# A change to a kernel

A Trainium2 kernel in raw Bass. Each change is traced through the code before it is run; then its result is given, and at the end why.

## The inputs

From the reference program:

~~~python
kernel_name = 'mk_flamingo_gated_d1_seqx_r8_f01f62'
~~~

The reference program's inputs, by name, type and shape:

~~~text
x: float32 [4, 256, 256]
fside_BxS2xS2_0: float32 [4, 256, 256]
ctx_1024: float32 [4, 256, 128]
g_xattn: float32 [1]
g_ffn: float32 [1]
L0_ffn_expert_wealth: float32 [8]
L0_ffn_conf_W: float32 [8, 256]
L0_ffn_conf_b: float32 [8]
L0_ffn_base_gate: float32 [256, 896]
L0_ffn_base_up: float32 [256, 896]
L0_ffn_base_down: float32 [896, 256]
L0_ffn_gate_A: float32 [8, 256, 64]
L0_ffn_gate_B: float32 [8, 64, 896]
L0_ffn_up_A: float32 [8, 256, 64]
L0_ffn_up_B: float32 [8, 64, 896]
L0_ffn_down_A: float32 [8, 896, 64]
L0_ffn_down_B: float32 [8, 64, 256]
~~~

## The kernel

This version passes the check below. Parts that the changes do not touch are left out, as marked.

~~~python
from contextlib import ExitStack
import concourse.bass as bass
from concourse import mybir
ALU = mybir.AluOpType
ACT = mybir.ActivationFunctionType
F32 = mybir.dt.float32
F32R = mybir.dt.float32r
I32 = mybir.dt.int32
U32 = mybir.dt.uint32
BF16 = mybir.dt.bfloat16
AX_X = mybir.AxisListType.X
P = 128
# ... lines 13 to 17 left out
GE = 2
def pair_tiles(pairs, groups):
    return (pairs + groups * (P - 1)) // P
def products_of(m):
    def split_product(outs, hi, lo, whi, wlo, first, last):
        n = len(outs)
        for i in range(n):
            m.matmul(outs[i], hi, whi[i], start=first, stop=False, skip_group_check=True)
        for i in range(n):
            m.matmul(outs[i], hi, wlo[i], start=False, stop=False, skip_group_check=True)
        for i in range(n):
            ins = m.matmul(outs[i], lo, whi[i], start=False, stop=last, skip_group_check=True)
        return ins
    return split_product
def build(nc, x, fside, ctxw, g_xattn, g_ffn, wealth, conf_W, conf_b,
          base_gate, base_up, base_down, gate_A, gate_B, up_A, up_B, down_A, down_B, xn, gun, yg, out):
    NB, S, H = x.shape
    I2 = ctxw.shape[2]
    E, _, R = gate_A.shape
    I = base_gate.shape[1]
    ER = E * R
    SCALING = 16.0 / 64.0
    TB = S // P
    NT = NB * TB
    HC, EC, IC = H // P, ER // P, I // P
    IH = I // 2
    K = 2
    NG = K * NT
    PAIRS = NG * P
    G = E // GE
    GR = GE * R
    PT = pair_tiles(PAIRS, G)
# ... lines 50 to 53 left out
    with stack:
        def sem(name):
            return stack.enter_context(nc.semaphore(name))
# ... lines 57 to 66 left out
        WdA_hi = sb("WdA_hi", [P, IC, G, GR], F32R)
        WdA_lo = sb("WdA_lo", [P, IC, G, GR], F32R)
# ... lines 69 to 78 left out
        pair_share = sb("pair_share", [P, PT])
# ... lines 80 to 85 left out
        with part1:
# ... lines 87 to 127 left out
            ptile = s1("ptile", [P, NG])
            prow = s1("prow", [P, NG])
# ... lines 130 to 138 left out
            attile = s1("attile", [P, NG, PT])
            attrib = s1("attrib", [P, NG, 4, PT], BF16)
# ... lines 141 to 144 left out
            best = s1("best", [P, 2, NT])
            key = s1("key", [P, NT])
            tiebreak = s1("tiebreak", [P, E])
            dif = s1("dif", [P, NT])
            part = s1("part", [P, 3, NG], BF16)
            rest = s1("rest", [P, 2, NG])
            quant = ExitStack()
            with quant:
                q1 = sb("q1", [P, NB, 4, H], F32, quant)
# ... lines 154 to 159 left out
            with quant:
                x2T_hi = sb("x2T_hi", [P, NB, 4, H], F32R, quant)[:, :, 2:4, :]
# ... lines 162 to 165 left out
            with quant:
                atrow = sb("atrow", [P, NG, P], BF16, quant)
        part2 = ExitStack()
        with part2:
            def s2(name, shape, dt=F32):
                return sb(name, shape, dt, part2)
            xin = s2("xin", [P, H])
            xT_hi = s2("xT_hi", [P, HC, P], F32R)
            xT_lo = s2("xT_lo", [P, HC, P], F32R)
            xa = s2("xa", [P, 2, GE, R])
            xaT_hi = s2("xaT_hi", [P, 2, P], F32R)
            xaT_lo = s2("xaT_lo", [P, 2, P], F32R)
            Wd_hi = s2("Wd_hi", [P, IC, H + GR], F32R)
            Wd_lo = s2("Wd_lo", [P, IC, H + GR], F32R)
            gb = s2("gb", [P, I])
            hbuf = s2("hbuf", [P, I])
            hT_hi = s2("hT_hi", [P, IC, P], F32R)
            hT_lo = s2("hT_lo", [P, IC, P], F32R)
            zb = s2("zb", [P, GE, R])
            zT_hi = s2("zT_hi", [P, P], F32R)
            zT_lo = s2("zT_lo", [P, P], F32R)
            yb = s2("yb", [P, 2, H])
# ... lines 188 to 195 left out
        with psum:
            pG = ps("pG", [P, 2, 512], F32, psum)
            pU = ps("pU", [P, 2, 512], F32, psum)
            pT = ps("pT", [P, 2, 512], F32, psum)
            pY = ps("pY", [P, 512], F32, psum)
# ... lines 201 to 222 left out
        s_conf, s_resid, s_wlo2 = sem("s_conf"), sem("s_resid"), sem("s_wlo2")
        s_logit, s_sig, s_dif, s_share = sem("s_logit"), sem("s_sig"), sem("s_dif"), sem("s_share")
        s_zero, s_warm, s_rounder = sem("s_zero"), sem("s_warm"), sem("s_rounder")
        s_before, s_onesb, s_iota = sem("s_before"), sem("s_onesb"), sem("s_iota")
        s_before0 = sem("s_before0")
        s_pickb, s_rank, s_atrow, s_attrib, s_sorted, s_plan = (sem("s_pickb"), sem("s_rank"), sem("s_atrow"), sem("s_attrib"),
                                                               sem("s_sorted"), sem("s_plan"))
        d_xin, d_y = sem("d_xin"), sem("d_y")
        d_bin = [sem("d_bin0"), sem("d_bin1")]
        s_gadd, s_uadd = sem("s_gadd"), sem("s_uadd")
        s_direct = sem("s_direct")
        s_xT, s_xhi, s_xlo = sem("s_xT"), sem("s_xhi"), sem("s_xlo")
        s_A, s_xac, s_xaT, s_xahi, s_xalo = sem("s_A"), sem("s_xac"), sem("s_xaT"), sem("s_xahi"), sem("s_xalo")
        s_g, s_u, s_silu, s_h = sem("s_g"), sem("s_u"), sem("s_silu"), sem("s_h")
        s_hT, s_hhi, s_hlo = sem("s_hT"), sem("s_hhi"), sem("s_hlo")
        s_Wd = sem("s_Wd")
        s_down, s_zc, s_zT, s_zhi, s_zlo, s_y, s_yc = (sem("s_down"), sem("s_zc"), sem("s_zT"), sem("s_zhi"), sem("s_zlo"),
                                                       sem("s_y"), sem("s_yc"))
        d_out, s_parts, s_pairs, s_dest1 = sem("d_out"), sem("s_parts"), sem("s_pairs"), sem("s_dest1")
        chunks = []
        def view(n):
            return raw[:, n % RING, :]
        def add(moves, hi, lo, width):
            chunks.append((moves, hi, lo, width))
        def add_rows(source, hi, lo):
            for i in range(2):
                cols = slice(i * IH, (i + 1) * IH)
                add([(view(len(chunks))[:, 0:IH], source[:, cols])], hi[:, cols], lo[:, cols], IH)
# ... lines 251 to 253 left out
        for c in range(HC):
            for gu, w in enumerate((gate_A, up_A)):
                add([(view(len(chunks)).rearrange("p (e r) -> p e r", e=E), w[:, c * P:(c + 1) * P, :].rearrange("e h r -> h e r"))],
                    WA_hi[:, c, gu].rearrange("p g r -> p (g r)"), WA_lo[:, c, gu].rearrange("p g r -> p (g r)"), ER)
        CH_A = len(chunks)
        for gu, w in enumerate((gate_B, up_B)):
            for g in range(G):
                add_rows(w[GE * g:GE * (g + 1)].rearrange("e r i -> (e r) i"), WB_hi[:, gu, g, :], WB_lo[:, gu, g, :])
        CH_B = len(chunks)
        for c in range(IC):
            add([(view(len(chunks)).rearrange("p (e r) -> p e r", e=E), down_A[:, c * P:(c + 1) * P, :].rearrange("e i r -> i e r"))],
                WdA_hi[:, c].rearrange("p g r -> p (g r)"), WdA_lo[:, c].rearrange("p g r -> p (g r)"), ER)
        CH_DA = len(chunks)
        for g in range(0, G, 2):
            add([(view(len(chunks)).rearrange("p (g h) -> p g h", g=2), down_B[GE * g:GE * (g + 2)].rearrange("(g a) r h -> (a r) g h", a=GE))],
                WdB_hi[:, g:g + 2, :].rearrange("p g h -> p (g h)"), WdB_lo[:, g:g + 2, :].rearrange("p g h -> p (g h)"), 2 * H)
        CH_1 = len(chunks)
        for c0 in range(0, IC, 2):
            c1 = min(c0 + 2, IC)
            w = (c1 - c0) * H
            add([(view(len(chunks))[:, 0:w].rearrange("p (c h) -> p c h", h=H),
                  base_down[c0 * P:c1 * P, :].rearrange("(c p) h -> p c h", p=P))],
                Wd_hi[:, c0:c1, 0:H], Wd_lo[:, c0:c1, 0:H], w)
# ... lines 277 to 280 left out
        PRE = NT - 2
# ... lines 282 to 287 left out
        def _(sp):
            xv = x.rearrange("b (j p) h -> p (b j) h", p=P)
            for b in range(NB):
                sp.dma_start(xs_all[:, 2 * b:2 * b + 2, :], xv[:, 2 * b:2 * b + 2, :]).then_inc(d_x[b], 16)
            for b in range(NB):
                sp.wait_ge(d_x[b], 16)
            for n, (moves, _, _, _) in enumerate(chunks):
                if n >= RING:
                    sp.wait_ge(s_wlo, min(n - RING + 1, CH_1))
                for dst, src in moves:
                    sp.dma_start(dst, src).then_inc(d_raw[n % RING], 16)
            ov = out.rearrange("b (j p) h -> b p j h", p=P)
            for b in range(NB):
                sp.wait_ge(s_resid, b + 1)
                sp.dma_start(ov[b], xs_all[:, TB * b:TB * (b + 1), :]).then_inc(d_out, 16)
            sp.wait_ge(d_out, 16 * NB)
            sp.wait_ge(d_y, 32 * PT)
        @block.gpsimd
        def _(pool):
            g = nc.gpsimd
            g.memset(ident[:, :], 0.0).then_inc(s_zero, 1)
            for i, value in enumerate((-0.5, 0.5)):
                g.memset(expo[:, i:i + 1], value).then_inc(s_expo, 1)
            for i, value in enumerate((ROUND, -ROUND)):
# ... lines 312 to 328 left out
            def split_lo(n):
                _, hi, lo, width = chunks[n]
                src = raw[:, n % RING, 0:width]
                if n >= CH_1:
                    src = src.rearrange("p (c h) -> p c h", h=H)
# ... lines 334 to 341 left out
            exponents = expo[:, :].unsqueeze(1).to_broadcast([P, HC, 2])
            def rstd_of(b):
                pool.wait_ge(s_var, b + 1)
                vs = mv[:, TB * b:TB * (b + 1), 1]
                g.tensor_scalar(vs, vs, LN_EPS, None, ALU.add).then_inc(s_eps, 1)
                pool.wait_ge(s_eps, b + 1)
                g.tensor_tensor(rstd[:, TB * b:TB * (b + 1)], vs, expo[:, 0:1].to_broadcast([P, TB]), ALU.pow).then_inc(s_rstd, 1)
            def roots(b):
                pool.wait_ge(s_ratio, b + 1)
                g.tensor_tensor(s_rs[:, b], ratio1[:, b, :].unsqueeze(2).to_broadcast([P, HC, 2]), exponents, ALU.pow).then_inc(s_srs, 1)
            def roots2(b):
                pool.wait_ge(s_ratio2, b + 1)
                g.tensor_tensor(s_rs2[:, b, :], ratio2[:, b:b + 1].to_broadcast([P, 2]), expo[:, :], ALU.pow).then_inc(s_srs2, 1)
            def rstd2_of(b):
                pool.wait_ge(s_var2, b + 1)
                vs = mv2[:, TB * b:TB * (b + 1), 1]
                g.tensor_scalar(vs, vs, LN_EPS, None, ALU.add).then_inc(s_eps2, 1)
                pool.wait_ge(s_eps2, b + 1)
                g.tensor_tensor(rstd2[:, TB * b:TB * (b + 1)], vs, expo[:, 0:1].to_broadcast([P, TB]), ALU.pow).then_inc(s_rstd2, 1)
# ... lines 361 to 387 left out
            def gather(j):
                if j:
                    pool.wait_ge(s_xT, j)
                g.indirect_dma_start(out=xin[:, :], out_offset=None, in_=xn,
                                     in_offset=bass.IndirectOffsetOnAxis(ap=tok[:, j:j + 1], axis=0)).then_inc(d_xin, 16)
            def gather_base(j):
                if j >= 3:
                    pool.wait_ge(s_gadd, j - 2)
                    pool.wait_ge(s_uadd, j - 2)
                g.indirect_dma_start(out=bin_[:, j % 2].rearrange("p a i -> p (a i)"), out_offset=None, in_=gun,
# ... lines 398 to 408 stand in the diff
                                     in_=yb[:, j % 2, :], in_offset=None, bounds_check=NB * S - 1, oob_is_err=False,
                                     compute_op=ALU.add).then_inc(d_y, 16)
            pool.wait_ge(s_plan, 1)
            pool.wait_ge(s_dest1, 1)
            pool.wait_ge(d_xn, 16 * NB)
            pool.wait_ge(s_share, 3)
            gather(0)
            gather(1)
            for i in range(3):
# ... lines 418 to 433 stand in the diff
            wv = fside.rearrange("b (j p) h -> p b j h", p=P)
            cv = ctxw.rearrange("b (j p) h -> p b j h", p=P)
            a.dma_start(gin[:, 0:1], g_xattn.rearrange("(a e) -> a e", a=1).to_broadcast([P, 1])).then_inc(d_gates, 16)
            a.dma_start(gin[:, 1:2], g_ffn.rearrange("(a e) -> a e", a=1).to_broadcast([P, 1])).then_inc(d_gates, 16)
            for b in range(NB):
                a.dma_start(q1[:, b, 2:4, :], wv[:, b]).then_inc(d_w[b], 16)
            def split(count, end=CH_1):
                for _ in range(count):
# ... lines 442 to 446 left out
                    if n >= CH_1:
                        src = src.rearrange("p (c h) -> p c h", h=H)
# ... lines 449 to 462 left out
            a.dma_start(rows[:, 0, :], conf_b.rearrange("(a e) -> a e", a=1).to_broadcast([P, E])).then_inc(d_small, 16)
            a.dma_start(rows[:, 1, :], wealth.rearrange("(a e) -> a e", a=1).to_broadcast([P, E])).then_inc(d_small, 16)
# ... lines 465 to 508 left out
            def unit_out(u):
                t, gu, i = unit_of(u)
                act.wait_ge(s_made, u + 1)
                k = u // 2
                if u == 0:
                    act.wait_ge(s_mm1, NB)
                if k >= 3 and i == 0:
                    act.wait_ge(d_bn[k % 3], 16 * (k // 3))
                a.copy(brow[:, k % 3, i * IH:(i + 1) * IH], unit_bank(u)[:, 0:IH]).then_inc(s_copied, 1)
                if i == 1:
                    act.wait_ge(s_copied, u + 1)
                    a.dma_start(gun[t * P:(t + 1) * P, gu * I:(gu + 1) * I], brow[:, k % 3, :]).then_inc(d_bn[k % 3], 16)
            def base_out(t):
                for u in range(4 * t, 4 * t + 4):
                    unit_out(u)
# ... lines 524 to 563 left out
            unit_out(0)
            split(1)
            unit_out(1)
            unit_out(2)
            scale2(3)
            unit_out(3)
            unit_out(4)
# ... lines 571 to 573 left out
            unit_out(5)
# ... lines 575 to 579 left out
            unit_out(6)
            unit_out(7)
            split(1)
            unit_out(8)
            split(1)
            unit_out(9)
            x2_hi(3)
            split(1)
            unit_out(10)
            resid(3)
            unit_out(11)
            split(3)
            act.wait_ge(s_logit, 1)
            a.activation(bids[:, :, :], bids[:, :, :], ACT.Sigmoid).then_inc(s_sig, 1)
            for u in range(12, 20):
                unit_out(u)
                split(1)
# ... lines 597 to 603 stand in the diff
            act.wait_ge(s_share, 3)
            def x_hi(j):
                act.wait_ge(s_xT, j + 1)
                if not (isinstance(j, int) and j == 0):
# ... lines 608 to 610 left out
                a.copy(xT_hi[:, :, :].rearrange("p c q -> p (c q)"), pX[:, 0:H]).then_inc(s_xhi, 1)
            def xa_hi(j, first=False):
                act.wait_ge(s_xaT, j + 1)
                if not first:
                    act.wait_ge(s_u, j)
                a.copy(xaT_hi[:, :, :].rearrange("p a q -> p (a q)"), pX[:, H:H + 2 * P]).then_inc(s_xahi, 1)
            def group(j):
                src = gid[0:1, j:j + 1] if isinstance(j, int) else gid[0:1, bass.ds(j, 1)]
                return act.value_load(src, min_val=0, max_val=G - 1)
            def down_A_group(j, i, g):
                if isinstance(j, int) and j == 0:
                    act.wait_ge(s_wlo, CH_DA)
                else:
                    act.wait_ge(s_down, j)
                to, w = ((Wd_hi, WdA_hi), (Wd_lo, WdA_lo))[i]
                a.copy(to[:, :, H:H + GR], w[:, :, bass.ds(g, 1), :].rearrange("p c a r -> p c (a r)")).then_inc(s_Wd, 1)
            def silu(j):
                act.wait_ge(s_gadd, j)
                a.activation(gb[:, :], gb[:, :], ACT.Silu).then_inc(s_silu, 1)
            def h_hi(j, first=False):
                act.wait_ge(s_hT, j + 1)
                if not first:
                    act.wait_ge(s_down, j)
                a.copy(hT_hi[:, :, :].rearrange("p c q -> p (c q)"),
                       pT[:, :, :].rearrange("p a q -> p (a q)")[:, 0:I]).then_inc(s_hhi, 1)
            def z_hi(j, first=False):
                act.wait_ge(s_zT, j + 1)
                if not first:
                    act.wait_ge(s_y, j)
                a.copy(zT_hi[:, :], pX[:, 0:P]).then_inc(s_zhi, 1)
            def tile(j, back2=True, back3=True, last=False):
                g = group(j - 1)
# ... lines 643 to 645 left out
                down_A_group(j - 1, 0, g)
                down_A_group(j - 1, 1, g)
                if not last:
                    x_hi(j + 1)
                silu(j)
# ... lines 651 to 657 stand in the diff
            x_hi(1)
            for i in range(3):
                act.wait_ge(d_bn[i], 16 * len(range(i, 2 * NT, 3)))
# ... lines 661 to 677 stand in the diff
            v = nc.vector
            chains = [0]
            s_chain = sem("s_chain")
            def link(ins):
# ... lines 682 to 692 left out
            def w_max(b):
                dve.wait_ge(s_wT, b + 1)
                v.tensor_reduce(amx[:, 1, b, :], A[4 + b][:, :].rearrange("p (c s) -> p c s", c=HC), AX_X, ALU.max,
# ... lines 696 to 699 left out
            def reciprocals(am, rc, low):
                link(v.tensor_scalar(rc, am, EPS, None, ALU.max))
                link(v.reciprocal(rc, rc))
                link(v.tensor_scalar(low, rc, EPS, EPS * EPS, ALU.mult, ALU.max))
            def x_norm(b):
                dve.wait_ge(s_rstd, b + 1)
                for t in range(TB * b, TB * (b + 1)):
                    v.tensor_scalar(q1[:, b, t % TB, :], xs_all[:, t, :], mv[:, t, 0:1], rstd[:, t:t + 1],
                                    ALU.subtract, ALU.mult).then_inc(s_xn, 1)
            def x_max(b):
                dve.wait_ge(s_xT1, b + 1)
                v.tensor_reduce(amx[:, 0, b, :], A[b][:, :].rearrange("p (c s) -> p c s", c=HC), AX_X, ALU.max,
                                apply_absolute_value=True).then_inc(s_xamax, 1)
            def quotient(b):
                dve.wait_ge(s_xamax, b + 1)
                for c in range(HC):
                    ins = v.tensor_scalar(ratio1[:, b, c:c + 1], amx[:, 0, b, c:c + 1], rc1[:, b, c:c + 1], low1[:, b, c:c + 1],
                                          ALU.mult, ALU.max)
                ins.then_inc(s_ratio, 1)
            def smooth(b):
# ... lines 720 to 722 left out
                for w in range(2):
                    qv = q1[:, b, 2 * w:2 * w + 2, :]
                    v.tensor_tensor(qv, qv, A[b][:, w * H:(w + 1) * H].unsqueeze(1).to_broadcast([P, 2, H]), ALU.mult).then_inc(s_smooth, 1)
                for w in range(2):
                    dve.wait_ge(s_smooth, 2 * b + 2)
                    v.tensor_reduce(A[b][:, 2 * w:2 * w + 2], q1[:, b, 2 * w:2 * w + 2, :], AX_X, ALU.max,
                                    apply_absolute_value=True).then_inc(s_am1, 1)
                dve.wait_ge(s_am1, 2 * b + 2)
                link(v.tensor_scalar(sc1[:, b, :], A[b][:, 0:4], EPS, 1.0 / QMAX, ALU.max, ALU.mult))
                v.reciprocal(inv1[:, b, :], sc1[:, b, :]).then_inc(s_inv1, 1)
            def deq1(b):
# ... lines 734 to 737 left out
                for j in range(TB):
                    ins = v.scalar_tensor_tensor(out=hq[:, b % 2, j, :], in0=A[b][:, j * S:(j + 1) * S],
                                                 scalar=sc1[:, b, j:j + 1], in1=rowb[:, 0, :], op0=ALU.mult, op1=ALU.mult)
                ins.then_inc(s_deq1, 1)
            def act_up(b):
                dve.wait_ge(s_sg, b + 1)
                v.tensor_tensor(q2[:, b, 0:2, :], A[4 + b][:, 0:2 * I2].rearrange("p (j q) -> p j q", j=TB), hq[:, b % 2, :, I2:2 * I2], ALU.mult).then_inc(s_a, 1)
            def c_max(b):
                dve.wait_ge(s_cT, b + 1)
                v.tensor_reduce(amx2[:, 1, b:b + 1], A[4 + b][:, 0:S], AX_X, ALU.max, apply_absolute_value=True).then_inc(s_camax, 1)
# ... lines 748 to 750 left out
            def a_max(b):
                dve.wait_ge(s_aT, b + 1)
                link(v.tensor_reduce(amx2[:, 0, b:b + 1], A[b][:, 0:S], AX_X, ALU.max, apply_absolute_value=True))
                v.tensor_scalar(ratio2[:, b:b + 1], amx2[:, 0, b:b + 1], rc2[:, b:b + 1], low2[:, b:b + 1],
                                ALU.mult, ALU.max).then_inc(s_ratio2, 1)
            def smooth2(b):
                dve.wait_ge(s_bc2, b + 1)
                dve.wait_ge(d_c[b], 16)
                link(v.tensor_tensor(q2[:, b].rearrange("p (w j) q -> p w j q", w=2), q2[:, b].rearrange("p (w j) q -> p w j q", w=2),
                                     A[b][:, 0:2 * I2].rearrange("p (w q) -> p w q", w=2).unsqueeze(2).to_broadcast([P, 2, 2, I2]),
                                     ALU.mult))
                link(v.tensor_reduce(A[b][:, 0:4], q2[:, b], AX_X, ALU.max, apply_absolute_value=True))
                link(v.tensor_scalar(sc2[:, b, :], A[b][:, 0:4], EPS, 1.0 / QMAX, ALU.max, ALU.mult))
                v.reciprocal(inv2[:, b, :], sc2[:, b, :]).then_inc(s_inv2, 1)
            def x1_rows(b):
                dve.wait_ge(s_mm2, b + 1)
                dve.wait_ge(s_crow, b + 1)
                for j in range(TB):
                    ins = v.scalar_tensor_tensor(out=A[b][:, j * H:(j + 1) * H], in0=A[b][:, j * H:(j + 1) * H],
                                                 scalar=sc2[:, b, j:j + 1], in1=rowb[:, 1, :], op0=ALU.mult, op1=ALU.mult)
# ... lines 771 to 773 left out
                v.tensor_tensor(xv_, xv_, xs_all[:, 2 * b:2 * b + 2, :], ALU.add).then_inc(s_x1, 1)
# ... lines 775 to 781 left out
            def x1_norm(b):
                dve.wait_ge(s_rstd2, b + 1)
                for t in range(TB * b, TB * (b + 1)):
                    v.tensor_scalar(q1[:, b, t % TB, :], A[b][:, t % TB * H:(t % TB + 1) * H], mv2[:, t, 0:1], rstd2[:, t:t + 1],
                                    ALU.subtract, ALU.mult).then_inc(s_x2, 1)
# ... lines 787 to 858 left out
            v.tensor_tensor(bids[:, :, :], A[1][:, 0:NT * E].rearrange("p (t e) -> p t e", t=NT), row(0), ALU.add).then_inc(s_logit, 1)
            dve.wait_ge(s_sig, 1)
            dve.wait_ge(s_tiebreak, E)
            tiebreak_b = tiebreak[:, :].unsqueeze(1).to_broadcast([P, NT, E])
            link(v.tensor_tensor(bids[:, :, :], bids[:, :, :], row(1), ALU.mult))
            for k in range(K):
                link(v.tensor_reduce(best[:, k, :], bids[:, :, :], AX_X, ALU.max))
                link(v.tensor_tensor(eq[:, :, :], bids[:, :, :], per_tile(best[:, k, :]), ALU.is_equal))
                link(v.tensor_tensor(eq[:, :, :], eq[:, :, :], tiebreak_b, ALU.mult))
                link(v.tensor_reduce(key[:, :], eq[:, :, :], AX_X, ALU.max))
                link(v.tensor_tensor(pick[:, k], tiebreak_b, per_tile(key[:, :]), ALU.is_equal))
                if k == 0:
                    link(v.scalar_tensor_tensor(out=bids[:, :, :], in0=pick[:, k], scalar=-BIG, in1=bids[:, :, :],
                                                op0=ALU.mult, op1=ALU.add))
                else:
                    v.tensor_tensor(dif[:, :], best[:, 0, :], best[:, 1, :], ALU.subtract).then_inc(s_dif, 1)
            pick_ = pick[:, :, :, :].rearrange("p k t (g a) -> p (k t) g a", a=GE)
            link(v.tensor_reduce(gp[:, :, :], pick_, AX_X, ALU.add))
            v.tensor_copy(pickb[:, :, :], gp[:, :, :]).then_inc(s_pickb, 1)
            v.tensor_reduce(par[:, :], pick_[:, :, :, 1], AX_X, ALU.add)
# ... lines 879 to 884 left out
            CNT = NG * G
            def floor_of(out_, in_, plus):
                link(v.tensor_scalar(out_, in_, 1.0 / P, plus - 0.5 + 0.5 / P, ALU.mult, ALU.add))
                link(v.tensor_scalar(out_, out_, ROUND, ROUND, ALU.add, ALU.subtract))
            floor_of(tiles_g[:, :], A[7][:, CNT:CNT + G], 1.0 - 1.0 / P)
            link(v.tensor_copy(csum[:, 0, G:2 * G], tiles_g[:, :]))
            for i, d in enumerate((1, 2)):
                link(v.tensor_tensor(csum[:, i + 1, G:2 * G], csum[:, i, G:2 * G], csum[:, i, G - d:2 * G - d], ALU.add))
            ends = csum[:, 2, G:2 * G]
            link(v.tensor_tensor(start_g[:, :], ends, tiles_g[:, :], ALU.subtract))
            link(v.scalar_tensor_tensor(out=place[:, :, :], in0=start_g[:, :].unsqueeze(1).to_broadcast([P, NG, G]), scalar=float(P),
                                        in1=A[7][:, 0:CNT].rearrange("p (g e) -> p g e", g=NG), op0=ALU.mult, op1=ALU.add))
            link(v.tensor_tensor(place[:, :, :], place[:, :, :], gp[:, :, :], ALU.mult))
            link(v.tensor_reduce(placef[:, :], place[:, :, :], AX_X, ALU.add))
            floor_of(ptile[:, :], placef[:, :], 0.0)
            link(v.scalar_tensor_tensor(out=prow[:, :], in0=ptile[:, :], scalar=-float(P), in1=placef[:, :], op0=ALU.mult, op1=ALU.add))
            dve.wait_ge(s_made, 8)
            dve.wait_ge(d_xn, 16 * NB)
            v.tensor_tensor(atrow[:, :, :], prow[:, :].unsqueeze(2).to_broadcast([P, NG, P]),
                            fcol[:, :].unsqueeze(1).to_broadcast([P, NG, P]), ALU.is_equal).then_inc(s_atrow, 1)
            link(v.tensor_tensor(attile[:, :, :], ptile[:, :].unsqueeze(2).to_broadcast([P, NG, PT]),
                                 fcol[:, 0:PT].unsqueeze(1).to_broadcast([P, NG, PT]), ALU.is_equal))
            v.tensor_tensor(attrib[:, :, 0, :], attile[:, :, :], fcol[:, 0:NG].unsqueeze(2).to_broadcast([P, NG, PT]), ALU.mult)
            v.tensor_scalar(attrib[:, :, 1, :], attile[:, :, :], frow[:, :], None, ALU.mult)
            v.tensor_tensor(attrib[:, :, 2, :], attile[:, :, :], par[:, :].unsqueeze(2).to_broadcast([P, NG, PT]), ALU.mult)
            v.tensor_copy(attrib[:, :, 3, :], attile[:, :, :]).then_inc(s_attrib, 1)
            link(v.tensor_tensor(past[:, :, :], fcol[0:1, 0:PT].unsqueeze(2).to_broadcast([1, PT, G]),
                                 ends[0:1].unsqueeze(1).to_broadcast([1, PT, G]), ALU.is_ge))
            link(v.tensor_reduce(gidf[:, :], past[:, :, :], AX_X, ALU.add))
# ... lines 914 to 917 left out
            v.tensor_scalar(mask[:, :, 1], sorted_[:, 2, :], SCALING, None, ALU.mult)
            v.tensor_scalar(mask[:, :, 0], sorted_[:, 2, :], -SCALING, SCALING, ALU.mult, ALU.add)
            link(v.scalar_tensor_tensor(out=destf[:, :], in0=sorted_[:, 0, :], scalar=float(P), in1=sorted_[:, 1, :],
                                        op0=ALU.mult, op1=ALU.add))
            link(v.tensor_tensor(sorted_[:, 3, :], sorted_[:, 3, :], fpad[:, :], ALU.mult))
            link(v.tensor_tensor(destf[:, :], destf[:, :], fpad[:, :], ALU.add))
            link(v.tensor_tensor(destf[:, :], destf[:, :], sorted_[:, 3, :], ALU.subtract))
            link(v.tensor_copy(dest[:, :], destf[:, :]))
            v.tensor_scalar(tok[:, :], dest[:, :], NT * P - 1, None, ALU.bitwise_and).then_inc(s_plan, 1)
            dve.wait_ge(s_share, 2)
            v.tensor_scalar(share[:, :, :], share[:, :, :], gates[:, 1:2], None, ALU.mult).then_inc(s_share, 1)
            v.tensor_scalar(dest1[:, :], dest[:, :], NT * P, None, ALU.bitwise_xor).then_inc(s_dest1, 1)
# ... lines 930 to 936 left out
            for i in range(3):
                ins = v.tensor_tensor(attrib[:, :, i, :], attile[:, :, :], part[:, i, :].unsqueeze(2).to_broadcast([P, NG, PT]), ALU.mult)
            ins.then_inc(s_parts, 1)
# ... lines 940 to 942 left out
            def x_lo(j):
                dve.wait_ge(s_xhi, j + 1)
                v.tensor_tensor(xT_lo[:, :, :].rearrange("p c q -> p (c q)"), pX[:, 0:H],
                                xT_hi[:, :, :].rearrange("p c q -> p (c q)"), ALU.subtract).then_inc(s_xlo, 1)
            def mask_of(j, a):
                m_ = mask[:, j, :] if isinstance(j, int) else mask[:, bass.ds(j, 1), :].rearrange("p a e -> p (a e)")
                if a == 1:
                    return m_.unsqueeze(2).to_broadcast([P, GE, R])
                return m_.unsqueeze(1).unsqueeze(3).to_broadcast([P, a, GE, R])
            def xa_mask(j, first=False):
                dve.wait_ge(s_A, j + 1)
                if not first:
# ... lines 955 to 965 stand in the diff
                v.tensor_tensor(xaT_lo[:, :, :].rearrange("p a q -> p (a q)"), pX[:, H:H + 2 * P],
                                xaT_hi[:, :, :].rearrange("p a q -> p (a q)"), ALU.subtract).then_inc(s_xalo, 1)
            def halves(ap):
                return ap.rearrange("p (a i) -> p a i", a=2)
            def g_add(j, slot):
                dve.wait_ge(s_g, j + 1)
                dve.wait_ge(d_bin[slot], 8 * j + (0, 8)[slot])
                dve.wait_ge(s_h, j)
                v.tensor_tensor(halves(gb[:, :]), pG[:, :, 0:IH], halves(bin_[:, slot, 0, :]), ALU.add).then_inc(s_gadd, 1)
            def u_add(j, slot):
                dve.wait_ge(s_u, j + 1)
                dve.wait_ge(s_hT, j)
                v.tensor_tensor(halves(hbuf[:, :]), pU[:, :, 0:IH], halves(bin_[:, slot, 1, :]), ALU.add).then_inc(s_uadd, 1)
            def h_mul(j):
                dve.wait_ge(s_silu, j + 1)
                dve.wait_ge(s_uadd, j)
                v.tensor_tensor(hbuf[:, :], hbuf[:, :], gb[:, :], ALU.mult).then_inc(s_h, 1)
            def h_lo(j):
                dve.wait_ge(s_hhi, j + 1)
                v.tensor_tensor(hT_lo[:, :, :].rearrange("p c q -> p (c q)"),
                                pT[:, :, :].rearrange("p a q -> p (a q)")[:, 0:I],
                                hT_hi[:, :, :].rearrange("p c q -> p (c q)"), ALU.subtract).then_inc(s_hlo, 1)
# ... lines 988 to 999 stand in the diff
                h_lo(j - 1)
                if back2:
                    y_copy(j - 2, slot, isinstance(j, int) and j <= 3)
                g_add(j, slot)
                if not last:
                    x_lo(j + 1)
                u_add(j, slot)
# ... lines 1007 to 1009 left out
                    xa_lo(j + 1)
                z_mask(j - 1, not back2)
            def late_lo(n):
                _, hi, lo, width = chunks[n]
# ... lines 1014 to 1021 stand in the diff
            x_lo(1)
            for i in range(3):
                dve.wait_ge(d_bn[i], 16 * len(range(i, 2 * NT, 3)))
            xa_mask(1)
            dve.wait_ge(s_u, 1)
            dve.wait_ge(s_silu, 1)
            v.tensor_tensor(halves(hbuf[:, :]), pU[:, :, 0:IH], halves(gb[:, :]), ALU.mult).then_inc(s_h, 1)
# ... lines 1029 to 1034 stand in the diff
            with dve.Fori(4, PT - 2, 2) as j:
# ... lines 1036 to 1047 stand in the diff
            pe.wait_ge(s_ident, 1)
            split_product = products_of(m)
            def w_T(b):
                pe.wait_ge(d_w[b], 16)
                for c in range(HC):
# ... lines 1053 to 1074 left out
            def along_rows(to, column, unit_rows):
                return m.matmul(to, column.to_broadcast([P, P]), unit_rows[:, :], start=True, stop=True)
# ... lines 1077 to 1125 left out
            def products2(b):
                pe.wait_ge(s_q2T, b + 1)
                for j in range(TB):
                    ins = m.matmul(A[b][:, j * H:(j + 1) * H], q2T[:, b % 2, 0, j * P:(j + 1) * P], q2T[:, b % 2, 1, :],
# ... lines 1130 to 1137 left out
            def logits(b):
# ... lines 1139 to 1141 left out
                for t in range(TB * b, TB * (b + 1)):
                    q = slice((t % TB) * P, (t % TB + 1) * P)
                    for c in range(HC):
                        ins = split_product([A[1][:, t * E:(t + 1) * E]], x2T_hi[:, b, c, q], x2T_lo[:, b, c, q],
# ... lines 1146 to 1153 left out
            def unit(u):
                t, gu, i = unit_of(u)
                b, q = t // TB, slice((t % TB) * P, (t % TB + 1) * P)
                if u == 0:
                    pe.wait_ge(s_resid, 1)
                if u >= 2:
                    pe.wait_ge(s_copied, u - 1)
                if u % 8 == 0:
                    pe.wait_ge(s_x2lo, b + 1)
                for c in range(HC):
                    if t == 0:
                        pe.wait_ge(s_wlo, 2 * (gu * HC + c) + i + 1)
                    ins = split_product([unit_bank(u)[:, 0:IH]], x2T_hi[:, b, c, q], x2T_lo[:, b, c, q],
                                        [Wbase_hi[:, gu, c, i * IH:(i + 1) * IH]], [Wbase_lo[:, gu, c, i * IH:(i + 1) * IH]],
                                        c == 0, c == HC - 1)
                ins.then_inc(s_made, 1)
            def base(t):
                for u in range(4 * t, 4 * t + 4):
                    unit(u)
# ... lines 1173 to 1218 left out
            unit(0)
            unit(1)
            factors2(3)
            unit(2)
            unit(3)
            unit(4)
# ... lines 1225 to 1227 left out
            unit(5)
# ... lines 1229 to 1233 left out
            unit(6)
            unit(7)
            unit(8)
            unit(9)
            x2_T(3)
            unit(10)
            unit(11)
            logits(3)
            for u in range(12, 17):
                unit(u)
# ... lines 1244 to 1246 left out
            CNT = NG * G
            pf = pickb[:, :, :].rearrange("p g e -> p (g e)")
            m.matmul(A[7][:, 0:CNT], beforeb[:, :], pf, start=True, stop=True)
            for d in range(1, NG):
                m.matmul(A[7][:, d * G:CNT], onesb[:, :], pf[:, 0:CNT - d * G], start=False, stop=True, skip_group_check=True)
            for g in range(NG):
                ins = m.matmul(A[7][:, CNT:CNT + G], onesb[:, :], pickb[:, g, :], start=False, stop=(g == NG - 1), skip_group_check=True)
            ins.then_inc(s_rank, 1)
            for u in range(17, 23):
                unit(u)
            pe.wait_ge(s_atrow, 1)
            pe.wait_ge(s_attrib, 1)
            for g in range(NG):
# ... lines 1260 to 1272 stand in the diff
                return pe.value_load(src, min_val=0, max_val=G - 1)
            def x_T(j):
                pe.wait_ge(d_xin, 16 * (j + 1))
                for c in range(HC):
                    ins = m.transpose(pX[:, c * P:(c + 1) * P], xin[:, c * P:(c + 1) * P], ident[:, :])
                ins.then_inc(s_xT, 1)
            def project_A(j, e):
                pe.wait_ge(s_xlo, j + 1)
                for c in range(HC):
                    wsl = [w[:, c, :, bass.ds(e, 1), :].rearrange("p a g r -> p a (g r)") for w in (WA_hi, WA_lo)]
                    ins = split_product([pX[:, H:2 * H].rearrange("p (a r) -> p a r", a=2)], xT_hi[:, c, :], xT_lo[:, c, :],
                                        [wsl[0]], [wsl[1]], c == 0, c == HC - 1)
                ins.then_inc(s_A, 1)
            def xa_T(j):
                pe.wait_ge(s_xac, j + 1)
                for gu in range(2):
                    ins = m.transpose(pX[:, H + gu * P:H + (gu + 1) * P], xa[:, gu].rearrange("p e r -> p (e r)"), ident[:, :])
                ins.then_inc(s_xaT, 1)
            def expand_B(j, gu, halves_, e, first=False):
                if halves_[0] == 0:
                    if gu == 0:
                        pe.wait_ge(s_xalo, j + 1)
                    if first:
                        pe.wait_ge(s_wlo, CH_B)
                    elif isinstance(j, int) and j == 1:
                        pe.wait_ge(s_h, 1)
                    else:
                        pe.wait_ge((s_gadd, s_uadd)[gu], j - 1)
                pp = (pG, pU)[gu]
                for i in halves_:
                    wsl = [w[:, gu, bass.ds(e, 1), i * IH:(i + 1) * IH].rearrange("p a w -> p (a w)") for w in (WB_hi, WB_lo)]
                    ins = split_product([pp[:, i, 0:IH]], xaT_hi[:, gu, :], xaT_lo[:, gu, :], [wsl[0]], [wsl[1]], not first, True)
                if i == 1:
                    ins.then_inc((s_g, s_u)[gu], 1)
            def h_T(j, first=False):
                pe.wait_ge(s_h, j + 1)
                if not first:
                    pe.wait_ge(s_hlo, j)
                for c in range(IC):
                    ins = m.transpose(pT[:, c // 4, (c % 4) * P:(c % 4 + 1) * P], hbuf[:, c * P:(c + 1) * P], ident[:, :])
                ins.then_inc(s_hT, 1)
            def down_products(j, chunks_, first=False):
                if chunks_[0] == 0:
                    pe.wait_ge(s_hlo, j + 1)
                    pe.wait_ge(s_Wd, 2 * (j + 1))
                    if first:
                        pe.wait_ge(s_wlo2, NCH - CH_1)
                    else:
                        pe.wait_ge(s_yc, j)
                        pe.wait_ge(s_zc, j)
                for c in chunks_:
                    ins = split_product([pY[:, 0:H + GR]], hT_hi[:, c, :], hT_lo[:, c, :],
                                        [Wd_hi[:, c, :]], [Wd_lo[:, c, :]], c == 0, c == IC - 1)
                if c == IC - 1:
                    ins.then_inc(s_down, 1)
# ... lines 1328 to 1337 stand in the diff
                if back2:
                    z_T(j - 2)
                expand_B(j, 0, (1,), e)
                expand_B(j, 1, (0,), e)
                if back2:
                    down_B_products(j - 2, group(j - 2))
# ... lines 1344 to 1346 left out
                down_products(j - 1, range(0, 3), not back2)
                if not last:
                    project_A(j + 1, group(j + 1))
                down_products(j - 1, range(3, IC - 1), not back2)
                if not last:
                    xa_T(j + 1)
# ... lines 1353 to 1359 stand in the diff
            for c in range(HC):
                base_product(1, c, xT_hi[:, c, :], xT_lo[:, c, :], False)
            xa_T(0)
            pe.wait_ge(s_copied, 4 * NT)
# ... lines 1364 to 1369 stand in the diff
            expand_B(0, 0, (0, 1), e, first=True)
            project_A(1, group(1))
            expand_B(0, 1, (0, 1), e, True)
            xa_T(1)
            h_T(0, True)
            tile(1, back2=False)
            tile(2)
            tile(3)
            with pe.Fori(4, PT - 2, 2) as j:
                tile(j)
# ... lines 1380 to 1389 stand in the diff
def kernel(**inputs):
    import numpy as _np
    import concourse.bacc as _bacc
    from concourse import mybir as _mybir
# ... lines 1394 to 1402 left out
    tiles = pair_tiles(pairs, inputs['L0_ffn_gate_A'].shape[0] // GE)
# ... lines 1404 to 1410 left out
~~~

## The check

Each version is built for the chip and then run in the instruction-level simulator with its race detector on. The run must end, and the outputs must be finite and agree with the reference within bounds. A version can fail by a data race, a semaphore race, a deadlock, NaN or inf, wrong values, a read of memory that it has not written, or a refusal by the build. The simulator fills memory that was never written with NaN and refuses most reads of bytes that still belong to an earlier tile. The race detector takes semaphore waits and drains, with what follows from them, as order. Queue order serves between TensorE's matmuls and transposes, except in the row-tile case below; on another engine it does not order a compute instruction's write after an earlier compute instruction's read, whatever the distance. It also counts as data races, when nothing orders them, two engines on one PSUM bank and 32-partition quadrant, reads included; two matmuls from different row tiles of one tiling mode into one bank and quadrant; and two Pool instructions in which different Q7 cores both read or both write the same 16 partitions, the cores being counted from each operand's start partition. A wait on an engine's compute instruction covers its earlier compute instructions. Most reads of SBUF or PSUM bytes last written under another tensor's name are refused, padding included.

## Change 1, to the kernel above

~~~diff
--- before.py
+++ after.py
@@ -398,11 +398,12 @@
                                      in_offset=bass.IndirectOffsetOnAxis(ap=tok[:, j:j + 1], axis=0)).then_inc(d_bin[j % 2], 16)
             rows_out = out.rearrange("b s h -> (b s) h")
             def add_to_tokens(j, k):
-                if k == 0:
+                second = k != j % 2
+                if not second:
                     pool.wait_ge(s_yc, j + 1)
-                if k or j:
-                    pool.wait_ge(d_y, 32 * j + 16 * k)
-                else:
+                if second:
+                    pool.wait_ge(d_y, 32 * j + 16)
+                elif j == 0:
                     pool.wait_ge(d_out, 16 * NB)
                 index = (dest, dest1)[k]
                 g.indirect_dma_start(out=rows_out, out_offset=bass.IndirectOffsetOnAxis(ap=index[:, j:j + 1], axis=0),
@@ -418,16 +419,17 @@
                 pool.wait_ge(d_bn[i], 16 * len(range(i, 2 * NT, 3)))
             pool.wait_ge(s_direct, 1)
             gather_base(1)
+            gather(2)
             gather_base(2)
             for j in range(1, PT + 4):
-                if 2 <= j < PT:
+                if 3 <= j < PT:
                     gather(j)
                 if 0 <= j - 4:
-                    add_to_tokens(j - 4, 1)
+                    add_to_tokens(j - 4, 1 - j % 2)
                 if 3 <= j < PT:
                     gather_base(j)
                 if 0 <= j - 3 < PT:
-                    add_to_tokens(j - 3, 0)
+                    add_to_tokens(j - 3, (j - 3) % 2)
         @block.scalar
         def _(act):
             a = nc.scalar
@@ -597,7 +599,7 @@
             act.wait_ge(s_dif, 1)
             a.activation(share[:, 0, :], dif[:, :], ACT.Sigmoid).then_inc(s_share, 1)
             a.activation(share[:, 1, :], dif[:, :], ACT.Sigmoid, scale=-1.0).then_inc(s_share, 1)
-            for u in range(20, 30):
+            for u in range(20, 4 * NT - 1):
                 unit_out(u)
             act.wait_ge(s_plan, 1)
             act.wait_ge(d_xn, 16 * NB)
@@ -651,7 +653,6 @@
                 if not last:
                     xa_hi(j + 1)
             x_hi(0)
-            unit_out(4 * NT - 2)
             unit_out(4 * NT - 1)
             xa_hi(0, first=True)
             a.activation(warm[:, :], gates[:, 0:1], ACT.Silu).then_inc(s_warm, 1)
@@ -661,17 +662,15 @@
             act.wait_ge(s_g, 1)
             a.activation(gb[:, :].rearrange("p (a i) -> p a i", a=2), pG[:, :, 0:IH], ACT.Silu).then_inc(s_silu, 1)
             xa_hi(1)
+            act.wait_ge(s_pairs, 1)
             split(NCH - CH_1, NCH)
             tile(1, back2=False)
             tile(2, back3=False)
             with act.Fori(3, PT - 1) as j:
                 tile(j)
             tile(PT - 1, last=True)
-            g = group(PT - 1)
             h_hi(PT - 1)
             z_hi(PT - 2)
-            down_A_group(PT - 1, 0, g)
-            down_A_group(PT - 1, 1, g)
             z_hi(PT - 1)
         @block.vector
         def _(dve):
@@ -955,11 +954,11 @@
                     dve.wait_ge(s_xaT, j)
                 v.tensor_tensor(xa[:, :, :, :], pX[:, H:2 * H].rearrange("p (a e r) -> p a e r", a=2, e=GE), mask_of(j, 2),
                                 ALU.mult).then_inc(s_xac, 1)
-            def z_mask(j, first=False):
+            def z_mask(j, first=False, source=pY[:, H:H + GR]):
                 dve.wait_ge(s_down, j + 1)
                 if not first:
                     dve.wait_ge(s_zT, j)
-                v.tensor_tensor(zb[:, :, :], pY[:, H:H + GR].rearrange("p (e r) -> p e r", e=GE), mask_of(j, 1),
+                v.tensor_tensor(zb[:, :, :], source.rearrange("p (e r) -> p e r", e=GE), mask_of(j, 1),
                                 ALU.mult).then_inc(s_zc, 1)
             def xa_lo(j):
                 dve.wait_ge(s_xahi, j + 1)
@@ -988,12 +987,12 @@
             def z_lo(j):
                 dve.wait_ge(s_zhi, j + 1)
                 v.tensor_tensor(zT_lo[:, :], pX[:, 0:P], zT_hi[:, :], ALU.subtract).then_inc(s_zlo, 1)
-            def y_copy(j, slot, early=False):
+            def y_copy(j, slot, early=False, source=pY[:, 0:H]):
                 dve.wait_ge(s_y, j + 1)
                 if not early:
                     dve.wait_ge(d_y, 32 * j - 32)
                 column = pair_share[:, j:j + 1] if isinstance(j, int) else pair_share[:, bass.ds(j, 1)]
-                v.tensor_tensor(yb[:, slot, :], pY[:, 0:H], column.to_broadcast([P, H]), ALU.mult).then_inc(s_yc, 1)
+                v.tensor_tensor(yb[:, slot, :], source, column.to_broadcast([P, H]), ALU.mult).then_inc(s_yc, 1)
             def tile(j, slot, back2=True, back3=True, last=False):
                 if back2:
                     z_lo(j - 2)
@@ -1014,8 +1013,6 @@
                 dve.wait_ge(s_whi, n + 1)
                 v.tensor_tensor(lo, raw[:, n % RING, 0:width].rearrange("p (c h) -> p c h", h=H), hi, ALU.subtract).then_inc(s_wlo2, 1)
             dve.wait_ge(s_resid, NB)
-            dve.wait_ge(s_pairs, 1)
-            v.tensor_reduce(pair_share[:, :], A[5][:, 0:3 * PT].rearrange("p (a j) -> p j a", a=3), AX_X, ALU.add)
             x_lo(0)
             xa_mask(0, True)
             xa_lo(0)
@@ -1029,6 +1026,8 @@
             xa_lo(1)
             for n in range(CH_1, NCH):
                 late_lo(n)
+            dve.wait_ge(s_pairs, 1)
+            v.tensor_reduce(pair_share[:, :], pY[:, H + GR:H + GR + 3 * PT].rearrange("p (a j) -> p j a", a=3), AX_X, ALU.add)
             tile(1, 1, back2=False)
             tile(2, 0, back3=False)
             tile(3, 1)
@@ -1036,12 +1035,12 @@
                 tile(j, 0)
                 tile(j + 1, 1)
             tile(PT - 1, (PT - 1) % 2, last=True)
+            h_lo(PT - 1)
             z_lo(PT - 2)
-            h_lo(PT - 1)
+            z_mask(PT - 1, source=pU[:, 0, 0:GR])
             y_copy(PT - 2, PT % 2)
-            z_mask(PT - 1)
             z_lo(PT - 1)
-            y_copy(PT - 1, (PT - 1) % 2)
+            y_copy(PT - 1, (PT - 1) % 2, source=pG[:, 0, 0:H])
         @block.tensor
         def _(pe):
             m = nc.tensor
@@ -1260,13 +1259,8 @@
                 ins = m.matmul(A[6][:, 0:4 * PT], atrow[:, g, :], attrib[:, g].rearrange("p a j -> p (a j)"),
                                start=(g == 0), stop=(g == NG - 1))
             ins.then_inc(s_sorted, 1)
-            for u in range(23, 4 * NT - 2):
+            for u in range(23, 4 * NT - 1):
                 unit(u)
-            pe.wait_ge(s_parts, 1)
-            for g in range(NG):
-                ins = m.matmul(A[5][:, 0:3 * PT], atrow[:, g, :], attrib[:, g, 0:3].rearrange("p a j -> p (a j)"),
-                               start=(g == 0), stop=(g == NG - 1))
-            ins.then_inc(s_pairs, 1)
             pe.wait_ge(s_plan, 1)
             def group(j):
                 src = gid[0:1, j:j + 1] if isinstance(j, int) else gid[0:1, bass.ds(j, 1)]
@@ -1328,10 +1322,28 @@
             def z_T(j):
                 pe.wait_ge(s_zc, j + 1)
                 m.transpose(pX[:, 0:P], zb[:, :, :].rearrange("p e r -> p (e r)"), ident[:, :]).then_inc(s_zT, 1)
-            def down_B_products(j, e):
+            def last_down_A(e):
+                pe.wait_ge(s_uadd, PT - 1)
+                pe.wait_ge(s_hhi, PT)
+                wsl = [w[:, :, bass.ds(e, 1), :].rearrange("p c a r -> p c (a r)") for w in (WdA_hi, WdA_lo)]
+                for i in range(2):
+                    for c in range(IC):
+                        m.matmul(pU[:, 0, 0:GR], hT_hi[:, c, :], wsl[i][:, c, :], start=(i == 0 and c == 0), stop=False,
+                                 skip_group_check=True)
+                pe.wait_ge(s_hlo, PT)
+                for c in range(IC):
+                    ins = m.matmul(pU[:, 0, 0:GR], hT_lo[:, c, :], wsl[0][:, c, :], start=False, stop=(c == IC - 1),
+                                   skip_group_check=True)
+                ins.then_inc(s_down, 1)
+            def last_down():
+                pe.wait_ge(s_gadd, PT - 1)
+                for c in range(IC):
+                    split_product([pG[:, 0, 0:H]], hT_hi[:, c, :], hT_lo[:, c, :],
+                                  [Wd_hi[:, c, 0:H]], [Wd_lo[:, c, 0:H]], c == 0, c == IC - 1)
+            def down_B_products(j, e, to=pY[:, 0:H]):
                 pe.wait_ge(s_zlo, j + 1)
                 wsl = [w[:, bass.ds(e, 1), :].rearrange("p a w -> p (a w)") for w in (WdB_hi, WdB_lo)]
-                split_product([pY[:, 0:H]], zT_hi[:, :], zT_lo[:, :], [wsl[0]], [wsl[1]], False, True).then_inc(s_y, 1)
+                split_product([to], zT_hi[:, :], zT_lo[:, :], [wsl[0]], [wsl[1]], False, True).then_inc(s_y, 1)
             def tile(j, back2=True, last=False):
                 e = group(j)
                 expand_B(j, 0, (0,), e)
@@ -1353,7 +1365,6 @@
                 down_products(j - 1, range(IC - 1, IC), not back2)
                 h_T(j)
             x_T(0)
-            unit(4 * NT - 2)
             unit(4 * NT - 1)
             pe.wait_ge(s_wlo, CH_A)
             project_A(0, group(0))
@@ -1364,6 +1375,11 @@
             for c in range(HC):
                 ins = base_product(0, c, xT_hi[:, c, :], xT_lo[:, c, :], False)
             ins.then_inc(s_direct, 1)
+            pe.wait_ge(s_parts, 1)
+            for g in range(NG):
+                ins = m.matmul(pY[:, H + GR:H + GR + 3 * PT], atrow[:, g, :], attrib[:, g, 0:3].rearrange("p a j -> p (a j)"),
+                               start=(g == 0), stop=(g == NG - 1))
+            ins.then_inc(s_pairs, 1)
             pe.wait_ge(s_xalo, 1)
             x_T(1)
             e = group(0)
@@ -1380,10 +1396,11 @@
                 tile(j + 1)
             tile(PT - 1, last=True)
             z_T(PT - 2)
+            last_down_A(group(PT - 1))
             down_B_products(PT - 2, group(PT - 2))
-            down_products(PT - 1, range(IC))
+            last_down()
             z_T(PT - 1)
-            down_B_products(PT - 1, group(PT - 1))
+            down_B_products(PT - 1, group(PT - 1), pG[:, 0, 0:H])
 _INS = ['x', 'fside_BxS2xS2_0', 'ctx_1024', 'g_xattn', 'g_ffn', 'L0_ffn_expert_wealth', 'L0_ffn_conf_W', 'L0_ffn_conf_b',
         'L0_ffn_base_gate', 'L0_ffn_base_up', 'L0_ffn_base_down', 'L0_ffn_gate_A', 'L0_ffn_gate_B', 'L0_ffn_up_A',
         'L0_ffn_up_B', 'L0_ffn_down_A', 'L0_ffn_down_B']
~~~

### Trace

**Step 1. The hunks in order.**
- Pool `add_to_tokens`: the waits on `d_y` change. `second = k != j % 2`; the first add of a tile loses its `d_y` wait.
- Pool loop: `gather(2)` moves before `gather_base(2)`; the order of k alternates with tile parity.
- ACT: `unit_out(30)` moves ahead of the `s_plan` wait; `s_pairs` is waited before `split(NCH - CH_1, NCH)`; the last `down_A_group` calls go.
- DVE: `z_mask` and `y_copy` take a `source`; the `pair_share` reduce moves after `late_lo` and reads `pY`; the tail is reordered and reads `pU` and `pG`.
- PE: `unit(30)` moves earlier; the pairs matmuls move after `s_direct` and go into `pY`; `last_down_A` and `last_down` are new.

Sizes: the calls with b = 3 give NB = 4, so NT = 8 and NG = 16. `csum` shifts of 1 and 2 suit G = 4. GR = 128 and H = 256. PT = (2048 + 508)//128 = 19.

**Step 2. Units 30 and 31.** PE runs `range(23, 31)`, then waits on `s_plan`, then runs unit 31. `unit(30)` waits `s_copied >= 29`, met by ACT's copy of unit 28. ACT's `range(20, 31)` then copies unit 30, and unit 31 follows `x_hi(0)`. Each unit is made once and copied once. `unit_out(30)` has k = 15 and waits `d_bn[0] >= 80`, which the five earlier stores to that slot fill. Nothing loops back to `s_plan`.

**Step 3. Pairs in `pY`.** Columns 384 to 440 fit in 512. Could `down_products(0)` with start=True disturb DVE's read? It waits `s_hlo >= 1`. `h_lo(0)` is in DVE's tile(1), after the reduce, so the wait covers it. `y_copy(0)` reads `pair_share` after `s_y >= 1`, which follows `z_lo(0)` through `s_zlo`, and that follows the reduce. That read is ordered.

**Step 4. Lifetime of `atrow` and `attrib`.** These belong to part1 and quant, whose space part2 may reuse. `Wd_hi` is now written after ACT's `s_pairs` wait, and `gb` after `s_g`, which PE signals after the pairs. But `xT_hi`, `xT_lo`, `xa`, `xaT_hi` and `xaT_lo` for tile 0 are written before the pairs matmuls. `gather_base(1)` waits only on `s_direct`, also before them. Whether those bytes overlap depends on allocations left out, so this remains a possibility and no finding.

**Step 5. Deadlock around `s_pairs`.** DVE signals `s_parts` before `x_lo(0)`, and PE's pairs need only that and its earlier queue. ACT reaches its wait after `xa_hi(1)`, whose producers are after the pairs on PE. DVE's `late_lo` then gets `s_whi` from ACT. The printed chain is acyclic.

**Step 6. The tail.** `u_add` and `g_add` run for tiles 1 to 18, so `s_uadd` and `s_gadd` reach 18 = PT-1, as `last_down_A` and `last_down` ask. `down_products` for 0 to 17 gives `s_down` = 18, and `last_down_A` makes 19. `z_mask(18)` waits 19 and then reads `pU[:, 0, 0:GR]`. ACT's `h_hi(18)` gives `s_hhi` = 19 and DVE's `h_lo(18)` gives `s_hlo` = 19, before either queue blocks on `z_T(17)`'s followers. `y_copy(17)` reads `pY` while PE writes `pG`, a different bank. `y_copy(18)` waits `s_y >= 19`, signalled after both `last_down` and the B product into `pG`. The tail's counts and banks hold.

**Step 7. Destinations of the adds.** Call the first and second adds of tile j F(j) and S(j). In pool iteration 4: S(0) uses k = 1 - 0 = 1, then F(1) uses k = 1. In iteration 5: S(1) uses k = 0, then F(2) uses k = 0. `dest1` is `dest` xor NT*P, and the bounds check keeps only one choice rank per call. So S(j) and F(j+1) add pairs of the same rank, and each token occurs once in that rank. The rows that are really updated are disjoint. Whether the detector resolves rows cannot be told from the printed lines.

**Step 8. Counts on `d_y`.** Every add increments `d_y` by 16. S(j) waits `32*j + 16`. At that point 2j + 1 adds were issued, so that is the full total and is exact. F(j) for j >= 1 waits only on `s_yc >= j + 1`. Hence S(j-1) and F(j) can be in flight together on one semaphore.

DVE still has `dve.wait_ge(d_y, 32 * j - 32)` in `y_copy(j)`, intended to mean that tile j-2's two adds have finished with `yb` slot j%2. First trip with the wait, j = 2, threshold 32:
- F(0) completes: 16.
- S(0) waits 16 and is issued, reading `yb[:, 0]`.
- F(1) waits `s_yc >= 2`, set by `y_copy(1)`, and is issued with no wait on S(0).
- `y_copy(2)` needs 32. S(0) can bring it there, but so can F(1), or eight engine increments from each.

Middle trip, j = 10, threshold 288: F(0) to F(8) and S(0) to S(7) total 272. S(8) and F(9) are both outstanding, and either can supply the last 16. Last trip, j = 18, threshold 544: S(16) and F(17) compete the same way.

**Step 9. Does another edge close it?** F(j-1) would need to come after `y_copy(j)`, but it waits only for `s_yc >= j`, from the previous copy. Conversely, S(j-2) must be finished before the copy. `gather(j+2)`, which PE needs, is issued before S(j-2) in pool iteration j+2. `gather_base(j+2)` comes after S(j-2)'s issue, but only the later `g_add(j+2)` waits for it. S(j-1) does wait for completion, but nothing before `y_copy(j)` waits for S(j-1).

Pool queue order does not help: the Trainium skill's DMA page says two DMAs through the same queue are not ordered, and that two in flight sharing a semaphore let a threshold pass on the later one's increments. The old version had every add wait for all earlier adds, which kept this threshold exact. The write to `yb[:, 0]` may then also overtake S(0)'s read of it.

**Step 10. Weighing.** The tail, the moved units and the `pY` reuse close. The overlay in step 4 and the detector's treatment of overlapping indirect adds in step 7 are possible data races resting on unseen facts. The `d_y` ambiguity is present in the printed lines from `y_copy(2)` onward on every schedule, since no order separates the two increments. The forecast is a semaphore race on `d_y`, with a data race as the main alternative.

Verdict before the run: it fails with a semaphore race (chance of passing: 12 in 100).

### Result

The version failed with a semaphore race.

~~~text
SemaphoreRace: DVE (I-3658) waits for semaphore $201 d_y >= 32, which can be met by Pool (I-346) (incremented it to 32) and also by Pool (I-346) (incremented it to 32), Pool (I-355) (incremented it to 48), Pool (I-363) (incremented it to 64): on hardware the wait may pass after either.
~~~

## Trying a fix

Steps 8 and 9 found this fault. The wait `d_y >= 32` in DVE's `y_copy(2)` must mean S(0) is complete, but F(1) adds to the same count unordered. The repair gives first and second adds separate counts, so their overlap stays and `y_copy(j)` waits for S(j-2) alone.

~~~diff
--- before.py
+++ after.py
@@ -228,5 +228,5 @@
         s_pickb, s_rank, s_atrow, s_attrib, s_sorted, s_plan = (sem("s_pickb"), sem("s_rank"), sem("s_atrow"), sem("s_attrib"),
                                                                sem("s_sorted"), sem("s_plan"))
-        d_xin, d_y = sem("d_xin"), sem("d_y")
+        d_xin, d_y = sem("d_xin"), [sem("d_y0"), sem("d_y1")]
         d_bin = [sem("d_bin0"), sem("d_bin1")]
         s_gadd, s_uadd = sem("s_gadd"), sem("s_uadd")
@@ -302,5 +302,6 @@
                 sp.dma_start(ov[b], xs_all[:, TB * b:TB * (b + 1), :]).then_inc(d_out, 16)
             sp.wait_ge(d_out, 16 * NB)
-            sp.wait_ge(d_y, 32 * PT)
+            for i in range(2):
+                sp.wait_ge(d_y[i], 16 * PT)
         @block.gpsimd
         def _(pool):
@@ -403,5 +404,7 @@
                     pool.wait_ge(s_yc, j + 1)
                 if second:
-                    pool.wait_ge(d_y, 32 * j + 16)
+                    pool.wait_ge(d_y[0], 16 * (j + 1))
+                    if j:
+                        pool.wait_ge(d_y[1], 16 * j)
                 elif j == 0:
                     pool.wait_ge(d_out, 16 * NB)
@@ -409,5 +412,5 @@
                 g.indirect_dma_start(out=rows_out, out_offset=bass.IndirectOffsetOnAxis(ap=index[:, j:j + 1], axis=0),
                                      in_=yb[:, j % 2, :], in_offset=None, bounds_check=NB * S - 1, oob_is_err=False,
-                                     compute_op=ALU.add).then_inc(d_y, 16)
+                                     compute_op=ALU.add).then_inc(d_y[int(second)], 16)
             pool.wait_ge(s_plan, 1)
             pool.wait_ge(s_dest1, 1)
@@ -991,5 +994,5 @@
                 dve.wait_ge(s_y, j + 1)
                 if not early:
-                    dve.wait_ge(d_y, 32 * j - 32)
+                    dve.wait_ge(d_y[1], 16 * j - 16)
                 column = pair_share[:, j:j + 1] if isinstance(j, int) else pair_share[:, bass.ds(j, 1)]
                 v.tensor_tensor(yb[:, slot, :], source, column.to_broadcast([P, H]), ALU.mult).then_inc(s_yc, 1)
~~~

`y_copy(j)` waits for 16*(j-1), the second adds up to S(j-2). S(j-1) is issued only after the same count, so its increment is ordered after the counted ones. S(j-2) itself waited for F(j-2), so both reads of the `yb` slot are closed. One more semaphore should fit. The memory overlay of step 4 and the overlapping adds of step 7 may still show as data races that this message hid. Chance of passing: 77 in 100.

The patched version passed the check.

The pass confirms the split of the counts: `y_copy(2)` can now be met only by S(0), which itself followed F(0). It is a cure; the patched version was not run on a chip. S(j) may still overlap F(j+1), so nothing of the change is given up beyond one more semaphore. SP's final wait needed the same split and got it. No run tested the moved `s_pairs` lines or the new tail alone.

## Why change 1 failed

The DMA page of the Trainium skill warns that, when two DMAs in flight share a semaphore, the later one's increments can fill a wait meant for the earlier one. A DMA's increment that a `>=` wait does not count must be ordered after that wait, or after the increments that the wait counts. F(1)'s was ordered after neither. The DVE wait stood in the passing kernel too. There every add after F(0) waited for the full earlier total, `32 * j + 16 * k`. A chip would be exposed (not run): `y_copy(2)` could overwrite `yb[:, 0]` while S(0) still reads it.

The trace in hindsight. The forecast was right. Step 8 decided it, and step 9 showed that no other edge closes it. Recounted, the totals hold: 32 needed at tile 2, 288 at tile 10 with 272 from the completed adds, and 544 at tile 18.

Step 4 has two false statements. "`xaT_hi` and `xaT_lo` for tile 0 are written before the pairs matmuls": nothing printed orders those writes with the matmuls, either way. "`gather_base(1)` waits only on `s_direct`": Pool first waits on `d_bn[i]` too.

Step 4 rested on left-out allocations, and the sizes in step 1 partly on inference. The patched version keeps the step 4 placement and the step 7 overlap of S(j) with F(j+1), so neither fails this check.

To carry over. When a change lets two DMAs that share a semaphore be in flight together, recheck every wait on that semaphore, including unchanged ones on other engines, for whether the later DMA's increments can stand in for the earlier one's.
